# A change to a kernel

A Trainium2 kernel in raw Bass. Each change is traced through the code before it is run; then its result is given, and at the end why.

## The inputs

From the reference program:

~~~python
kernel_name = 'mk_conv_attn_hybrid_d2_conv_nhwc256_r4_432037'
~~~

The reference program's inputs, by name, type and shape:

~~~text
x: float32 [4, 16, 16, 64]
L0_conv_offset_w: float32 [3, 3, 64, 27]
L0_conv_offset_b: float32 [1, 1, 1, 27]
L0_conv_dcn_weight: float32 [64, 64, 3, 3]
L1_attn_w_qkv: float32 [768, 64]
L1_attn_w_out: float32 [64, 256]
L1_attn_b_out: float32 [64]
L1_attn_w1: float32 [256, 64]
L1_attn_wv: float32 [256, 64]
L1_attn_w2: float32 [64, 256]
L1_attn_ln1_g: float32 [64]
L1_attn_ln1_b: float32 [64]
L1_attn_ln2_g: float32 [64]
L1_attn_ln2_b: float32 [64]
L1_ffn_U_i: float32 [64, 64]
L1_ffn_V_i: float32 [64, 64]
L1_ffn_b_i: float32 [64]
L1_ffn_U_f: float32 [64, 64]
L1_ffn_V_f: float32 [64, 64]
L1_ffn_b_f: float32 [64]
L1_ffn_U_c: float32 [64, 64]
L1_ffn_V_c: float32 [64, 64]
L1_ffn_b_c: float32 [64]
L1_ffn_U_o: float32 [64, 64]
L1_ffn_V_o: float32 [64, 64]
L1_ffn_b_o: float32 [64]
~~~

## The kernel

This version passes the check below. Parts that the changes do not touch are left out, as marked.

~~~python
from contextlib import ExitStack
import numpy as np
import concourse.bass as bass
from concourse import mybir
F32 = mybir.dt.float32
BF16 = mybir.dt.bfloat16
ALU = mybir.AluOpType
ACT = mybir.ActivationFunctionType
AX = mybir.AxisListType
P = 128
B, SIDE, C = 4, 16, 64
N = SIDE * SIDE
TAPS = 9
OFFS = 3 * TAPS
OFFS2 = 2 * OFFS
ZC = TAPS * C // 2
HALVES = N // P
NHEADS, HD = 8, 32
HG = NHEADS * HD // P
HPG = NHEADS // HG
DFF = 256
FT = DFF // P
TT = 32
NT = N // TT
STEPS = TT
HC = C // 2
RING = 2 * STEPS
HATS_AT = 3
FIRST = EXP_TABLE = -3
QUERIES = -2
BLOCKS = (-2, -1, 0, 2)
HEADS = (12, 20)
PROJECT = 20
PROJECTED = 21
GELU_TABLE = 20
WIDEN = 22
GELU = 23
NARROW = 24
NORM_1 = 25
NARROWED = 26
NORM_2 = 28
TOKENS = 29
AGGR = (22, 27, 30)
CELL_INPUT = 31
CELL_READY = 32
LEAD = 33
OUT_LAG = 1
GN_EPS = LN_EPS = 1e-5
COLS_LOAD = 4608
COLS_GROUPS = 4096
COLS_LN = 5632
COLS_TURN = 256
COLS_TURNED = 2048
NS_STEP = 650
NS_EARLY = 800
NS_FILL = 215
NS_SCORES, NS_TURN, NS_WEIGH, NS_QUERIES = 535, 274, 260, 480
NS_PROJECT, NS_WIDEN, NS_NARROW, NS_INPUT, NS_PRELOAD, NS_STATES = 430, 545, 420, 160, 800, 210
K_ID, K_PAIR = 0, P
K_BASE = K_PAIR + P
K_GRID = K_BASE + HALVES * TAPS * 2
K_END = K_GRID + SIDE
CW_OW, CW_OB = 0, TAPS * OFFS2
CW_END = CW_OB + 1
AW_QKV, AW_OUT, AW_W1, AW_WV = 0, 768, 768 + HG * C, 768 + HG * C + DFF
AW_W2 = AW_WV + DFF
AW_BO = AW_W2 + FT * C
AW_END = AW_BO + 1
LW_V, LW_U, LW_END = 0, 3 * C, 6 * C
VEC_BO, VEC_G1, VEC_B1, VEC_G2, VEC_B2 = range(5)
def hybrid_kernel(nc, x_fm2, x_fm, conv_w, dcn_w, attn_w, lstm_w, vecs, consts, out):
    ctx = ExitStack()
    with ctx:
        def sb(name, shape, dt=F32):
            return ctx.enter_context(nc.sbuf_tensor(name, shape, dt))
        def bank(name):
            return ctx.enter_context(nc.psum_tensor(name, [P, 512], F32))
        def sem(name):
            return ctx.enter_context(nc.semaphore(name))
        X2 = sb("X2", [P, 2, N])
        X = sb("X", [C, B, N])
        CW = sb("CW", [P, CW_END])
        DW = sb("DW", [P, 2, TAPS * C])
        AW = sb("AW", [P, AW_END])
        LW = sb("LW", [C + 1, LW_END])
        VEC = sb("VEC", [P, 5, C])
        K = sb("K", [P, K_END])
# ... lines 88 to 91 left out
        OW = CW[:, CW_OW:CW_OB].rearrange("p (t o) -> p t o", t=TAPS)
        OB = CW[0:OFFS2, CW_OB:CW_OB + 1]
# ... lines 94 to 99 left out
        XN = sb("XN", [P, 2, SIDE + 2, SIDE + 2])
        XC = sb("XC", [P, 2, N])
        OM = sb("OM", [OFFS2, 2, N])
        POS = sb("POS", [P, 2, B, TAPS, HALVES])
        MK = sb("MK", [P, B, TAPS, HALVES])
        HAT = sb("HAT", [P, 2, B, TAPS, HALVES, SIDE])
        A = sb("A", [P, 4, HALVES, N])
        AT = sb("AT", [P, 4, 2, HALVES, P])
        Z = sb("Z", [P, 2, B, TAPS, C])
# ... lines 109 to 113 left out
        Y = sb("Y", [P, NT, C])
        YB = sb("YB", [P, NT, C])
        TB = sb("TB", [P, NT, C])
        YF = sb("YF", [P, B, N])
        KF = sb("KF", [P, HG, B, N])
        V = sb("V", [P, B, HALVES, NHEADS * HD])
        QB = sb("QB", [P, HG, B, HPG, TT])
        nmax = sb("nmax", [P, 2])
        rinv = sb("rinv", [P, 2])
        E = sb("E", [P, 2, N])
        ET = sb("ET", [P, 2, HALVES, P])
        O = sb("O", [P, HG, TT, B])
        AY = sb("AY", [P, P])
        R1 = sb("R1", [P, C])
        R2 = sb("R2", [P, C])
        X1 = sb("X1", [P, C])
        GE = sb("GE", [P, FT, P])
        FF = sb("FF", [P, FT, P])
# ... lines 132 to 134 left out
        half_neg = sb("half_neg", [P, NT])
        T1 = sb("T1", [P, NT, C])
        LN3 = sb("LN3", [P, C])
        XT = sb("XT", [C + 1, NT, TT, B])
        VW = sb("VW", [P, 3, C])
        UW = sb("UW", [C + 1, 3, C])
        H = sb("H", [P, RING, B])
        SA = sb("SA", [C, 2, B, 3])
        TO = sb("TO", [C, B])
        OUT = sb("OUT", [P, 2, C])
        scrap = sb("scrap", [1, 2 * NT])
        FB = sb("FB", [P, 512], BF16)
# ... lines 147 to 151 left out
        b_t0 = (banks[0], banks[6])
        b_c0, b_c1, b_cs, b_s0, b_s1, b_et, b_pv, b_t = banks
        b_cell = [b_c0, b_c1]
        b_s = [b_s0, b_s1]
        b_v = [b_t, b_c0, b_c1, b_pv]
        rsum = [b_s[i][:, N:N + 1] for i in range(2)]
        CS = b_cs[C:P, 0:3 * B].rearrange("p (b q) -> p b q", q=3)
        TC = b_cs[C:P, 3 * B:4 * B]
# ... lines 160 to 171 left out
        k_mm, k_sb, v_mm, v_sb, yb_done = (sem(n) for n in ("k_mm", "k_sb", "v_mm", "v_sb", "yb_done"))
# ... lines 173 to 175 left out
        y_mm, r_done, ay_done, h_mm, ge_done, ff_done, ff_mm, t_mv, t_rs, t1_done, ln3_done, xt_mm, xt_done = (
            sem(n) for n in ("y_mm", "r_done", "ay_done", "h_mm", "ge_done", "ff_done", "ff_mm", "t_mv",
                             "t_rs", "t1_done", "ln3_done", "xt_mm", "xt_done"))
        x1_norm, x1_gain, x1_done, r2_norm, r2_gain = (sem(n) for n in (
            "x1_norm", "x1_gain", "x1_done", "r2_norm", "r2_gain"))
        st_done = sem("st_done")
        tp_link = sem("tp_link")
# ... lines 183 to 186 left out
        GROUPS = [(b, k) for b in range(B) for k in range(TAPS)]
        UNITS = [(hg, b) for hg in range(HG) for b in range(B)]
        NU = len(UNITS)
        LAST = NT * STEPS
        def start(m):
            return m * STEPS - LEAD
        def at(g):
            return [(m, g - start(m)) for m in range(NT) if FIRST <= g - start(m) < LEAD]
        def leaving(g):
            m, o = divmod(g - OUT_LAG, STEPS)
            return m - 1 if o == 0 and 1 <= m <= NT else None
        VALUES_AT = (QUERIES, QUERIES + 1, 0, 1)
        VALUES_OUT_AT = (QUERIES, QUERIES + 1, 2, 3)
        SCORES_AT = [2 * u for u in range(NU)]
        EXP_AT = [2 * u + 1 for u in range(NU)]
        SUM_AT = [2 * u + 2 for u in range(NU)]
        TURN_AT = [2 * u + 3 for u in range(NU)]
        TURNED_AT = [2 * u + 4 for u in range(NU)]
        WEIGH_AT = [2 * u + 5 for u in range(NU)]
        EVERY = range(start(0) + FIRST, LAST + OUT_LAG + 2)
        def gate_out(m, gate, rows, cols):
            half, place = ((0, 0), (0, P), (C, 0))[gate]
            return b_cell[m % 2][half + rows.start:half + rows.stop, place + cols.start:place + cols.stop]
        @block.sync
        def _(sp):
            sp.dma_start(X2[:], x_fm2).then_inc(ld_x, 16)
            sp.dma_start(CW[:], conv_w).then_inc(ld_cw, 16)
            sp.dma_start(DW[:], dcn_w).then_inc(ld_dw, 16)
            sp.dma_start(AW[:], attn_w).then_inc(ld_aw, 16)
            sp.dma_start(VEC[:], vecs.rearrange("(o v) c -> o v c", o=1).to_broadcast([P, 5, C])).then_inc(ld_v, 16)
            for m in range(NT):
                sp.wait_ge(out_add, m + 1)
                if m >= 1:
                    sp.wait_ge(stored, 16 * m)
                sp.dma_start(out[m], OUT[:, m % 2, :]).then_inc(stored, 16)
            sp.wait_ge(stored, NT * 16)
        @block.gpsimd
        def _(pool):
            def link(ins, n=[0]):
                n[0] += 1
                ins.then_inc(p_link, 1)
                pool.wait_ge(p_link, n[0])
# ... lines 229 to 231 left out
            nc.gpsimd.memset(VW[:], 0.0).then_inc(zeroed, 1)
            nc.gpsimd.memset(XT[:], 1.0).then_inc(zeroed, 1)
            nc.gpsimd.memset(SA[:], 1.0).then_inc(zeroed, 1)
            nc.gpsimd.memset(YF[:], 0.0).then_inc(zeroed, 1)
# ... lines 236 to 239 left out
            pool.wait_ge(gn_var, 1)
            link(nc.gpsimd.tensor_scalar(gvar[:], gvar[:], GN_EPS, None, ALU.add))
            nc.gpsimd.tensor_tensor(grs[:, :, 0], gvar[:, :, 0], half_neg[:, 0:2], ALU.pow).then_inc(gn_rs, 1)
            pool.wait_ge(ld_lw, 16)
            for g, s in ((0, 0.5), (1, 1.0), (2, 0.5)):
                nc.gpsimd.tensor_scalar(VW[0:C, g, :], LW[0:C, LW_V + C * g:LW_V + C * (g + 1)], 0.5 * s, None,
                                        ALU.mult).then_inc(lw_done, 1)
                nc.gpsimd.tensor_scalar(UW[:, g, :], LW[:, LW_U + C * g:LW_U + C * (g + 1)], s, None,
                                        ALU.mult).then_inc(lw_done, 1)
            for i in range(2):
                half = slice(4 * i, 4 * i + 4)
                pool.wait_ge(ln0_mv, 4 * (i + 1))
                link(nc.gpsimd.tensor_scalar(rs0[:, half, 0], mv0[:, half, 1], LN_EPS, None, ALU.add))
                nc.gpsimd.tensor_tensor(rs0[:, half, 0], rs0[:, half, 0], half_neg[:, half], ALU.pow).then_inc(ln0_rs, 1)
            pool.wait_ge(ld_v, 16)
            pool.wait_ge(t0_sb, 2)
            nc.gpsimd.tensor_tensor(TB[:], T0[:], VEC[:, VEC_B2:VEC_B2 + 1, :].to_broadcast([P, NT, C]),
                                    ALU.add).then_inc(yb_done, 1)
            pool.wait_ge(y_done, NT)
            nc.gpsimd.tensor_tensor(YB[:], Y[:], VEC[:, VEC_BO:VEC_BO + 1, :].to_broadcast([P, NT, C]),
                                    ALU.add).then_inc(yb_done, 1)
            def inverse_root(m, j):
                i = 3 * m + j + 1
                pool.wait_ge(t_mv, i)
                nc.gpsimd.tensor_scalar(rs[:, j, :], mv[:, j, 1:2], LN_EPS, None, ALU.add).then_inc(tp_link, 1)
                pool.wait_ge(tp_link, i)
                nc.gpsimd.tensor_tensor(rs[:, j, :], rs[:, j, :], half_neg[:, 0:1], ALU.pow).then_inc(t_rs, 1)
            def normalised(m, u):
                i = NU * m + u
                pool.wait_ge(e_inv, i + 1)
                nc.gpsimd.tensor_scalar(E[:, i % 2, :], E[:, i % 2, :], rinv[:, i % 2:i % 2 + 1], 1.0, ALU.mult, ALU.mult
                                        ).then_inc(e_norm, 1)
            for g in EVERY:
                for m, o in at(g):
                    if m > 0 and o in SUM_AT:
                        normalised(m, SUM_AT.index(o))
                    if o in AGGR:
                        inverse_root(m, AGGR.index(o))
                    if o == NORM_1:
                        pool.wait_ge(x1_norm, m + 1)
                        nc.gpsimd.tensor_tensor(X1[:], X1[:], VEC[:, VEC_G1, :], ALU.mult).then_inc(x1_gain, 1)
                        pool.wait_ge(x1_gain, m + 1)
                        nc.gpsimd.tensor_tensor(X1[:], X1[:], VEC[:, VEC_B1, :], ALU.add).then_inc(x1_done, 1)
                    if o == NORM_2:
                        pool.wait_ge(r2_norm, m + 1)
                        nc.gpsimd.tensor_tensor(R2[:], R2[:], VEC[:, VEC_G2, :], ALU.mult).then_inc(r2_gain, 1)
                        pool.wait_ge(r2_gain, m + 1)
                        nc.gpsimd.tensor_tensor(T1[:, m, :], R2[:], TB[:, m, :], ALU.add).then_inc(t1_done, 1)
        @block.tensor
        def _(pe):
            def fill(cols, idle):
                while cols >= 128:
                    n = min(cols, 512)
                    nc.tensor.matmul(idle[:, 0:n], FB[:, 0:P], FB[:, 0:n], start=True, stop=True)
                    cols -= n
            pe.wait_ge(fb_zero, 1)
            fill(COLS_LOAD, banks[7])
            pe.wait_ge(ld_k, 16)
            pe.wait_ge(gn_sent, 2)
            nc.tensor.matmul(b_misc[:, 0:4], pair, gme[:].rearrange("p j s -> p (j s)"),
                             start=True, stop=True).then_inc(gn_avg, 1)
            fill(COLS_GROUPS, banks[7])
            pe.wait_ge(ld_cw, 16)
            pe.wait_ge(xn_done, 2)
# ... lines 304 to 309 left out
            def z(i):
                b, pt = divmod(i, 2)
                if i >= 3:
                    pe.wait_ge(z_sb, 2 * (i - 2))
                for m in range(2):
                    nc.tensor.matmul(b_z[2 * (i % 3) + m][:, 0:ZC],
                                     XC[:, b // 2, P * pt:P * (pt + 1)], DW[:, b % 2, ZC * m:ZC * (m + 1)],
                                     start=True, stop=True).then_inc(z_mm, 1)
# ... lines 318 to 329 left out
            def turn(g):
                pe.wait_ge(a_done, g + 1)
                if g == 0:
                    pe.wait_ge(dist, 1)
                if g >= 3:
                    pe.wait_ge(at_sb, g - 2)
                for pt in range(2):
                    for h in range(HALVES):
                        q = 2 * pt + h
                        mm = nc.tensor.transpose(b_at[g % 3][:, P * q:P * (q + 1)],
                                                 A[:, g % 4, h, P * pt:P * (pt + 1)], ident)
                mm.then_inc(at_mm, 1)
            def gather(g):
                b, k = GROUPS[g]
                pe.wait_ge(at_sb, g + 1)
                if g == 0:
                    pe.wait_ge(z_sb, 4 * B)
                if k == 0 and b >= 2:
                    pe.wait_ge(t0f_done, 2 * (b - 1))
                for pt in range(2):
                    mm = nc.tensor.matmul(b_cv[b % 2][C * pt:C * (pt + 1), 0:N], Z[:, pt, b, k, :],
                                          AT[:, g % 4, pt, :, :], start=(k == 0), stop=(k == TAPS - 1))
                mm.then_inc(cv_mm, 1)
# ... lines 353 to 358 left out
            for n in range(NT):
                mm = nc.tensor.transpose(b_t0[n // 4][:, C * (n % 4):C * (n % 4 + 1)],
                                         T0F[:, n, :, :].rearrange("p t b -> p (t b)"), ident[0:C, 0:C])
                if n % 4 == 3:
                    mm.then_inc(t0_mm, 1)
            fill(COLS_LN, banks[7])
            for i in range(2):
                for n in range(4 * i, 4 * i + 4):
                    pe.wait_ge(y_done, n + 1)
                    mm = nc.tensor.transpose(banks[1 + i][0:C, P * (n % 4):P * (n % 4 + 1)], Y[:, n, :], ident)
                    fill(COLS_TURN, banks[7])
                mm.then_inc(yt_mm, 1)
            fill(COLS_TURNED, banks[7])
            pe.wait_ge(ld_aw, 16)
            pe.wait_ge(zeroed, 10)
# ... lines 374 to 378 left out
            def values(b):
                if b == 3:
                    pe.wait_ge(k_sb, 4)
                for h in range(HALVES):
                    mm = nc.tensor.matmul(b_v[b][:, 256 * h:256 * (h + 1)], YF[:, b, P * h:P * (h + 1)],
                                          AW[:, AW_QKV + 512:AW_QKV + 768], start=True, stop=True)
                mm.then_inc(v_mm, 1)
            def queries(m):
                if m >= 1:
                    pe.wait_ge(et_sb, NU * m)
                else:
                    pe.wait_ge(k_sb, 3)
                for hg in range(HG):
                    mm = nc.tensor.matmul(b_et[:, P * hg:P * (hg + 1)], AW[:, AW_QKV + P * hg:AW_QKV + P * (hg + 1)],
                                          YF[:, :, TT * m:TT * (m + 1)], start=True, stop=True)
                mm.then_inc(q_mm, 1)
                return NS_QUERIES
            def scores(m, u):
                hg, b = UNITS[u]
                i = NU * m + u
                if b == 0:
                    pe.wait_ge(q_done, NU * m + HPG * (hg + 1))
                if i >= 2:
                    pe.wait_ge(e_inv, i - 1)
                else:
                    pe.wait_ge(k_sb, 4)
                nc.tensor.matmul(b_s[i % 2][:, 0:N], QB[:, hg, b, :, :].rearrange("p h t -> p (h t)"), KF[:, hg, b, :],
                                 start=True, stop=True).then_inc(s_mm, 1)
                return NS_SCORES
            def turn_probs(m, u):
                i = NU * m + u
                if u == 0:
                    pe.wait_ge(q_done, NU * (m + 1))
                elif i >= 1:
                    pe.wait_ge(et_sb, i)
                pe.wait_ge(e_norm, i + 1)
                for h in range(HALVES):
                    mm = nc.tensor.transpose(b_et[:, P * h:P * (h + 1)], E[:, i % 2, P * h:P * (h + 1)], ident)
                mm.then_inc(et_mm, 1)
                return NS_TURN
            def weigh(m, u):
                hg, b = UNITS[u]
                i = NU * m + u
                pe.wait_ge(et_sb, i + 1)
                if i < B:
                    pe.wait_ge(v_sb, B)
                if u == 0 and m >= 1:
                    pe.wait_ge(ff_done, m)
                if u == B:
                    pe.wait_ge(o_done, HG * m + 1)
                for half in range(HALVES):
                    for h in range(HPG):
                        r = slice(HD * h, HD * (h + 1))
                        c = slice(P * hg + HD * h, P * hg + HD * (h + 1))
                        mm = nc.tensor.matmul(b_pv[r, P * hg + TT * b:P * hg + TT * (b + 1)], V[:, b, half, c],
                                              ET[:, i % 2, half, TT * h:TT * (h + 1)], start=(half == 0),
                                              stop=(half == HALVES - 1), skip_group_check=True)
                mm.then_inc(pv_mm, 1)
                return NS_WEIGH
            def project_turned(m):
                pe.wait_ge(o_done, HG * (m + 1))
                if m >= 1:
                    pe.wait_ge(xt_done, m)
                if m >= 2:
                    pe.wait_ge(out_add, m - 1)
                for hg in range(HG):
                    mm = nc.tensor.matmul(b_t[0:C, 0:P], AW[:, AW_OUT + C * hg:AW_OUT + C * (hg + 1)],
                                          O[:, hg, :, :].rearrange("p t b -> p (t b)"), start=(hg == 0), stop=(hg == HG - 1))
                mm.then_inc(yf_mm, 1)
                return NS_PROJECT
            def project(m):
                for hg in range(HG):
                    mm = nc.tensor.matmul(b_pv[:, 0:C], O[:, hg, :, :].rearrange("p t b -> p (t b)"),
                                          AW[:, AW_OUT + C * hg:AW_OUT + C * (hg + 1)], start=(hg == 0), stop=(hg == HG - 1))
                mm.then_inc(y_mm, 1)
                return NS_PROJECT
            def widen(m, part):
                dst = (b_t, b_pv)[part]
                if part == 0:
                    pe.wait_ge(ay_done, m + 1)
                else:
                    pe.wait_ge(r_done, 2 * m + 1)
                for j in range(FT):
                    w = AW_W1 + P * (FT * part + j)
                    mm = nc.tensor.matmul(dst[:, P * j:P * (j + 1)], AW[:, w:w + P], AY[:], start=True, stop=True)
                mm.then_inc(h_mm, 1)
                return NS_WIDEN
            def narrow(m):
                pe.wait_ge(ff_done, m + 1)
                for j in range(FT):
                    mm = nc.tensor.matmul(b_t[:, 0:C], FF[:, j, :], AW[:, AW_W2 + C * j:AW_W2 + C * (j + 1)],
                                          start=(j == 0), stop=(j == FT - 1))
                mm.then_inc(ff_mm, 1)
                return NS_NARROW
            def turn_input(m):
                pe.wait_ge(ln3_done, m + 1)
                nc.tensor.transpose(b_t[0:C, 0:P], LN3[:], ident).then_inc(xt_mm, 1)
                return NS_INPUT
            def turn_states(m):
                pe.wait_ge(h_done, STEPS * (m + 1))
                pe.wait_ge(xt_done, min(m + 2, NT))
                r = slice(STEPS * (m % 2), STEPS * (m % 2) + STEPS)
                nc.tensor.transpose(b_t[:, 0:C], H[0:C, r, :].rearrange("p s b -> p (s b)"), ident[0:C, 0:C]
                                    ).then_inc(out_mm, 1)
                return NS_STATES
            def preload(m):
                pe.wait_ge(xt_done, m + 1)
                if m >= 2:
                    pe.wait_ge(gates, STEPS * (m - 1))
                    pe.wait_ge(o_gate, STEPS * (m - 1))
                else:
                    pe.wait_ge(v_sb, B)
                    pe.wait_ge(lw_done, 6)
                    pe.wait_ge(zeroed, 10)
                for gate in range(3):
                    nc.tensor.matmul(gate_out(m, gate, slice(0, C), slice(0, P)), UW[:, gate, :],
                                     XT[:, m, :, :].rearrange("p s b -> p (s b)"), start=(gate != 1), stop=True,
                                     skip_group_check=True)
                return NS_PRELOAD
            def beside(g):
                ns = 0
                for m, o in at(g):
                    if o == QUERIES:
                        ns += queries(m)
                    if m == 0 and o in VALUES_AT:
                        values(VALUES_AT.index(o))
                    ahead = 2 if m == 0 else 0
                    if o + ahead in SCORES_AT:
                        ns += scores(m, SCORES_AT.index(o + ahead))
                    if o in WEIGH_AT:
                        ns += weigh(m, WEIGH_AT.index(o))
                    if o in TURN_AT:
                        ns += turn_probs(m, TURN_AT.index(o))
                    if o == PROJECT:
                        ns += project_turned(m)
                    if o == PROJECTED:
                        ns += project(m)
                    if o == WIDEN:
                        ns += widen(m, 0)
                    if o == WIDEN + 1:
                        ns += widen(m, 1)
                    if o == NARROW:
                        ns += narrow(m)
                    if o == CELL_INPUT:
                        ns += turn_input(m)
                    if o == CELL_READY:
                        ns += preload(m)
                if leaving(g) is not None:
                    ns += turn_states(leaving(g))
                return ns
            for g in EVERY:
                if 0 <= g < LAST:
                    m, s = divmod(g, STEPS)
                    if g >= 1:
# ... lines 533 to 537 left out
                        if gate == 1:
                            mm.then_inc(ig_mm, 1)
                    mm.then_inc(o_mm, 1)
                ns = beside(g)
                if 0 <= g < LAST - 1:
                    fill(512 * ((NS_STEP - ns) // NS_FILL), b_cell[(m + 1) % 2])
                elif start(0) + PROJECT <= g < -1:
                    fill(512 * (NS_EARLY // NS_FILL), b_cell[1])
        @block.scalar
        def _(act):
            act.dma_start(K[:], consts).then_inc(ld_k, 16)
# ... lines 549 to 555 left out
            def z_out(i):
                b, pt = divmod(i, 2)
                for m in range(2):
                    act.wait_ge(z_mm, 2 * i + m + 1)
                    nc.scalar.copy(Z[:, pt, b, :, :].rearrange("p k f -> p (k f)")[:, ZC * m:ZC * (m + 1)],
                                   b_z[2 * (i % 3) + m][:, 0:ZC]).then_inc(z_sb, 1)
# ... lines 562 to 571 left out
            def hats_abs(b):
                v = HAT[:, :, b, :, :, :].rearrange("p d k h v -> p d (k h v)")
                act.wait_ge(dist, b + 1)
                nc.scalar.activation(v, v, ACT.Abs).then_inc(hat_abs, 1)
            def hats_relu(b):
                v = HAT[:, :, b, :, :, :].rearrange("p d k h v -> p d (k h v)")
                act.wait_ge(hat_abs, b + 1)
                nc.scalar.activation(v, v, ACT.Relu, bias=1.0, scale=-1.0).then_inc(hat_act, 1)
# ... lines 580 to 609 left out
            def blocks(m, part):
                act.wait_ge(q_mm, m + 1)
                if m >= 1:
                    act.wait_ge(s_mm, NU * m)
                hg = part // 2
                for h in range(2 * (part % 2), 2 * (part % 2) + 2):
                    r = slice(HD * h, HD * (h + 1))
                    nc.scalar.mul(QB[r, hg, :, h, :], b_et[r, P * hg:P * (hg + 1)].rearrange("p (b t) -> p b t", b=B),
                                  HD ** -0.5).then_inc(q_done, 1)
            def exponents(m, u):
                i = NU * m + u
                act.wait_ge(s_max, i + 1)
                if i >= 2:
                    act.wait_ge(et_mm, i - 1)
                nc.scalar.activation(E[:, i % 2, :], b_s[i % 2][:, 0:N], ACT.Exp, bias=nmax[:, i % 2:i % 2 + 1],
                                     accum_out=rsum[i % 2]).then_inc(e_done, 1)
            def turned(m, u):
                i = NU * m + u
                act.wait_ge(et_mm, i + 1)
                if i >= 2:
                    act.wait_ge(pv_mm, i - 1)
                nc.scalar.copy(ET[:, i % 2, :, :].rearrange("p h q -> p (h q)"), b_et[:, 0:N]).then_inc(et_sb, 1)
            def table_for(function, place):
                nc.scalar.activation(scrap[:, place:place + 1], half_neg[0:1, 0:1], function)
            def gelu(m):
                act.wait_ge(h_mm, 2 * m + 1)
                nc.scalar.activation(GE[:].rearrange("p j q -> p (j q)"), b_t[:, 0:FT * P], ACT.Gelu).then_inc(ge_done, 1)
            act.wait_ge(zeroed, 10)
            for g in EVERY:
                if 0 <= g < LAST:
                    m, s = divmod(g, STEPS)
                    act.wait_ge(ig_mm, g + 1)
                    nc.scalar.activation(SA[:, 0, :, 1:3].rearrange("p b g -> p g b"),
                                         b_cell[m % 2][0:C, 0:2 * P].rearrange("p (g s b) -> p g s b", g=2, b=B)[:, :, s, :],
                                         ACT.Tanh).then_inc(gates, 1)
                    act.wait_ge(o_mm, g + 1)
# ... lines 646 to 667 left out
        def _(dve):
            def link(ins, n=[0]):
                n[0] += 1
                ins.then_inc(v_link, 1)
                dve.wait_ge(v_link, n[0])
# ... lines 673 to 681 left out
            link(nc.vector.tensor_tensor(gsq[:], gmv[:, :, 0:1], gmv[:, :, 0:1], ALU.mult))
            nc.vector.tensor_tensor(gme[:, :, 1:2], gsq[:], gmv[:, :, 1:2], ALU.add).then_inc(gn_sent, 1)
            dve.wait_ge(gn_avg, 1)
            link(nc.vector.tensor_copy(gmv[:].rearrange("p j s -> p (j s)"), b_misc[:, 0:4]))
# ... lines 686 to 700 left out
            for i in range(4):
# ... lines 702 to 704 left out
                for bb in range(2):
                    ins = nc.vector.tensor_tensor(POS[:, :, 2 * j + bb, :, h].rearrange("p d k -> p k d"),
                                                  src[:, bb], base[:, h], ALU.add)
            link(ins)
            pos = POS[:].rearrange("p d b k h -> p (d b k h)")
            nc.vector.tensor_scalar(MK[:], MK[:], 0.5, 0.5, ALU.mult, ALU.add)
            link(nc.vector.tensor_scalar(pos, pos, 0.0, float(SIDE + 1), ALU.max, ALU.min))
            def distances(b):
                kh = TAPS * HALVES
                p_b = POS[:, :, b, :, :].rearrange("p d k h -> p d (k h)")
                nc.vector.tensor_tensor(HAT[:, :, b, :, :, :].rearrange("p d k h v -> p d (k h) v"),
                                        p_b[:, :, :, None].to_broadcast([P, 2, kh, SIDE]),
                                        grid[:, None, None, :].to_broadcast([P, 2, kh, SIDE]),
                                        ALU.subtract).then_inc(dist, 1)
            def masked(b):
                dve.wait_ge(hat_act, b + 1)
                v = HAT[:, 0, b, :, :, :].rearrange("p k h v -> p (k h) v")
                m = MK[:, b, :, :].rearrange("p k h -> p (k h)")
                link(nc.vector.tensor_tensor(v, v, m[:, :, None].to_broadcast([P, TAPS * HALVES, SIDE]), ALU.mult))
            def sampled(b):
                dve.wait_ge(cv_mm, TAPS * (b + 1))
                if b == 0:
                    dve.wait_ge(ld_x1, 16)
                low, high = (b_cv[b % 2][C * i:C * (i + 1), 0:N].rearrange("p (n t) -> p n t", t=TT) for i in range(2))
                nc.vector.tensor_tensor(T0F[:, :, :, b], low, X[:, b, :].rearrange("p (n t) -> p n t", t=TT), ALU.add
                                        ).then_inc(t0f_done, 1)
                dve.wait_ge(t0f_done, 2 * b + 1)
                nc.vector.tensor_tensor(T0F[:, :, :, b], high, T0F[:, :, :, b], ALU.add).then_inc(t0f_done, 1)
            distances(0)
            distances(1)
            for g, (b, k) in enumerate(GROUPS):
# ... lines 736 to 742 left out
                nc.vector.tensor_tensor(A[:, g % 4, :, :].rearrange("p h (y x) -> p h y x", y=SIDE),
                                        HAT[:, 0, b, k, :, :, None].to_broadcast(sh),
                                        HAT[:, 1, b, k, :, None, :].to_broadcast(sh), ALU.mult).then_inc(a_done, 1)
                if k == 7 and b >= 1:
                    sampled(b - 1)
# ... lines 748 to 767 left out
            def values_out(b):
                dve.wait_ge(v_mm, b + 1)
                nc.vector.tensor_copy(V[:, b, :, :].rearrange("p h d -> p (h d)"), b_v[b][:]).then_inc(v_sb, 1)
            def largest(m, u):
                i = NU * m + u
                dve.wait_ge(s_mm, i + 1)
                nc.vector.tensor_reduce(nmax[:, i % 2:i % 2 + 1], b_s[i % 2][:, 0:N], AX.X, ALU.max, negate=True
                                        ).then_inc(s_max, 1)
            def inverse_sum(m, u):
                i = NU * m + u
                dve.wait_ge(e_done, i + 1)
                if i >= 2:
                    dve.wait_ge(e_norm, i - 1)
                nc.vector.reciprocal(rinv[:, i % 2:i % 2 + 1], rsum[i % 2]).then_inc(e_inv, 1)
            def normalised(m, u):
                i = NU * m + u
                dve.wait_ge(e_inv, i + 1)
                nc.vector.tensor_scalar(E[:, i % 2, :], E[:, i % 2, :], rinv[:, i % 2:i % 2 + 1], None, ALU.mult
                                        ).then_inc(e_norm, 1)
            def heads_out(m, hg):
                dve.wait_ge(pv_mm, NU * m + B * (hg + 1))
                if m >= 1:
                    dve.wait_ge(y_mm, m)
                nc.vector.tensor_copy(O[:, hg, :, :].rearrange("p t b -> p b t"),
                                      b_pv[:, P * hg:P * (hg + 1)].rearrange("p (b t) -> p b t", b=B)).then_inc(o_done, 1)
            def norm_stats(m, j, src):
                nc.vector.bn_stats(st[:, j, :], src).then_inc(st_done, 1)
            def norm_aggr(m, j):
                dve.wait_ge(st_done, 3 * m + j + 1)
                nc.vector.bn_aggr(mv[:, j, :], st[:, j, :]).then_inc(t_mv, 1)
            def norm_apply(m, j, dst, src):
                dve.wait_ge(t_rs, 3 * m + j + 1)
                return nc.vector.tensor_scalar(dst, src, mv[:, j, 0:1], rs[:, j, :], ALU.subtract, ALU.mult)
            def first(g):
                for m, o in at(g):
                    if m == 0 and o in VALUES_OUT_AT[:2]:
                        values_out(VALUES_OUT_AT.index(o))
                    if m == 0 and o == VALUES_OUT_AT[-1] + 3:
                        dve.wait_ge(v_sb, B)
                        nc.vector.memset(CS, 0.0).then_inc(cs_zero, 1)
                    if o in EXP_AT:
                        largest(m, EXP_AT.index(o))
                    if o in HEADS:
                        heads_out(m, HEADS.index(o))
                    if o == PROJECTED:
                        dve.wait_ge(yf_mm, m + 1)
                        nc.vector.tensor_scalar(AY[0:C, :], b_t[0:C, 0:P], AW[0:C, AW_BO:AW_BO + 1], None, ALU.add
                                                ).then_inc(ay_done, 1)
                    if o == AGGR[0]:
                        dve.wait_ge(r_done, 2 * m + 1)
                        norm_stats(m, 0, R1[:])
                    if o == NARROW:
                        dve.wait_ge(ge_done, m + 1)
                        dve.wait_ge(h_mm, 2 * m + 2)
                        nc.vector.tensor_tensor(FF[:].rearrange("p j q -> p (j q)"), b_pv[:, 0:FT * P],
                                                GE[:].rearrange("p j q -> p (j q)"), ALU.mult).then_inc(ff_done, 1)
                    if o == NORM_1:
                        norm_apply(m, 0, X1[:], R1[:]).then_inc(x1_norm, 1)
                    if o == NARROWED:
                        dve.wait_ge(ff_mm, m + 1)
                        dve.wait_ge(x1_done, m + 1)
                        nc.vector.tensor_tensor(R2[:], b_t[:, 0:C], X1[:], ALU.add).then_inc(r_done, 1)
                    if o == AGGR[1]:
                        norm_aggr(m, 1)
                    if o == NORM_2:
                        norm_apply(m, 1, R2[:], R2[:]).then_inc(r2_norm, 1)
                    if o == AGGR[2]:
                        norm_aggr(m, 2)
                    if o == CELL_INPUT:
                        norm_apply(m, 2, LN3[:], T1[:, m, :]).then_inc(ln3_done, 1)
                    if o == CELL_READY:
                        dve.wait_ge(xt_mm, m + 1)
                        nc.vector.tensor_copy(XT[0:C, m, :, :].rearrange("p t b -> p (t b)"), b_t[0:C, 0:P]
                                              ).then_inc(xt_done, 1)
                if leaving(g - 1) is not None:
                    m = leaving(g - 1)
                    dve.wait_ge(out_mm, m + 1)
                    if m >= 2:
                        dve.wait_ge(stored, 16 * (m - 1))
                    nc.vector.scalar_tensor_tensor(out=OUT[:, m % 2, :], in0=b_t[:, 0:C], scalar=0.5, in1=T1[:, m, :],
                                                   op0=ALU.mult, op1=ALU.add).then_inc(out_add, 1)
            def second(g):
                for m, o in at(g):
                    if o == AGGR[0]:
                        norm_aggr(m, 0)
            def third(g):
                for m, o in at(g):
                    if o in SUM_AT:
                        inverse_sum(m, SUM_AT.index(o))
                        if m == 0:
                            normalised(m, SUM_AT.index(o))
                    if o == PROJECTED:
                        dve.wait_ge(y_mm, m + 1)
                        nc.vector.tensor_tensor(R1[:], b_pv[:, 0:C], YB[:, m, :], ALU.add).then_inc(r_done, 1)
                    if o == NARROWED:
                        dve.wait_ge(r_done, 2 * m + 2)
                        norm_stats(m, 1, R2[:])
                    if o == TOKENS:
                        dve.wait_ge(t1_done, m + 1)
                        norm_stats(m, 2, T1[:, m, :])
            for g in EVERY:
                cell_step = 0 <= g < LAST
                first(g)
                if cell_step:
                    if g >= 1:
                        dve.wait_ge(h_done, g)
                    else:
                        dve.wait_ge(cs_zero, 1)
                    nc.vector.scalar_tensor_tensor(out=SA[:, 1, :, 2], in0=H[0:C, (g - 1) % RING, :], scalar=0.5,
                                                   in1=CS[:, :, 2], op0=ALU.mult, op1=ALU.mult).then_inc(u_done, 1)
                second(g)
                if cell_step:
                    dve.wait_ge(gates, g + 1)
                    dve.wait_ge(u_done, g + 1)
                    nc.vector.tensor_tensor_scan(CS.rearrange("p b q -> p (b q)"),
                                                 SA[:, 0, :, :].rearrange("p b q -> p (b q)"),
                                                 SA[:, 1, :, :].rearrange("p b q -> p (b q)"), 0.0,
                                                 op0=ALU.mult, op1=ALU.add).then_inc(cell, 1)
                third(g)
                if cell_step:
                    dve.wait_ge(tanh_c, g + 1)
                    dve.wait_ge(o_gate, g + 1)
                    if g % STEPS == 0 and g >= RING:
                        dve.wait_ge(out_mm, g // STEPS - 1)
                    nc.vector.scalar_tensor_tensor(out=H[0:C, g % RING, :], in0=TO[:], scalar=1.0, in1=TC,
                                                   op0=ALU.add, op1=ALU.mult).then_inc(h_done, 1)
def shape_constants():
    k = np.zeros((P, K_END), np.float32)
    p = np.arange(P)
    k[p, K_ID + p] = 1.0
    k[:, K_PAIR:K_PAIR + P] = np.where(p[:, None] // 2 == p[None, :] // 2, 0.5, 0.0)
    base = np.zeros((P, HALVES, TAPS, 2), np.float32)
    for h in range(HALVES):
# ... lines 901 to 904 left out
    k[:, K_GRID:K_GRID + SIDE] = np.arange(1, SIDE + 1)
    return k
def packed(i):
    f = {n: np.asarray(a) for n, a in i.items()}
# ... lines 909 to 938 left out
    a["consts"] = shape_constants()
    return a
def kernel(**inputs):
    import concourse.bacc as _bacc
    from concourse.bass_utils import run_bass_kernel_spmd as _run
    nc = _bacc.Bacc("TRN2", target_bir_lowering=False, num_devices=1)
    arrays = packed(inputs)
    args = [nc.dram_tensor(f"in_{n}", a.shape, F32, kind="ExternalInput").ap() for n, a in arrays.items()]
    out = nc.dram_tensor("out_0_dram", (NT, P, C), F32, kind="ExternalOutput").ap()
    hybrid_kernel(nc, *args, out)
    r = _run(nc, [{f"in_{n}": a for n, a in arrays.items()}], core_ids=[0])
    tiles = r.results[0]["out_0_dram"].reshape(NT, TT, B, C)
    return tiles.transpose(2, 0, 1, 3).reshape(B, SIDE, SIDE, C)
~~~

## The check

Each version is built for the chip and then run in the instruction-level simulator with its race detector on. The run must end, and the outputs must be finite and agree with the reference within bounds. A version can fail by a data race, a semaphore race, a deadlock, NaN or inf, wrong values, a read of memory that it has not written, or a refusal by the build. The simulator fills memory that was never written with NaN and refuses most reads of bytes that still belong to an earlier tile.

## Change 1, to the kernel above

~~~diff
--- before.py
+++ after.py
@@ -30,20 +30,19 @@
 QUERIES = -2
 BLOCKS = (-2, -1, 0, 2)
 HEADS = (12, 20)
+GELU_TABLE = 19
 PROJECT = 20
 PROJECTED = 21
-GELU_TABLE = 20
 WIDEN = 22
 GELU = 23
 NARROW = 24
-NORM_1 = 25
-NARROWED = 26
-NORM_2 = 28
-TOKENS = 29
-AGGR = (22, 27, 30)
-CELL_INPUT = 31
-CELL_READY = 32
-LEAD = 33
+NARROWED = 25
+STATS = (22, 25, 28)
+AGGR = (23, 26, 28)
+NORM = (24, 27, 29)
+CELL_INPUT = 30
+CELL_READY = 31
+LEAD = 32
 OUT_LAG = 1
 GN_EPS = LN_EPS = 1e-5
 COLS_LOAD = 4608
@@ -51,11 +50,12 @@
 COLS_LN = 5632
 COLS_TURN = 256
 COLS_TURNED = 2048
-NS_STEP = 650
-NS_EARLY = 800
-NS_FILL = 215
-NS_SCORES, NS_TURN, NS_WEIGH, NS_QUERIES = 535, 274, 260, 480
-NS_PROJECT, NS_WIDEN, NS_NARROW, NS_INPUT, NS_PRELOAD, NS_STATES = 430, 545, 420, 160, 800, 210
+NS_STEP = 820
+NS_FILL = 54
+MOST = 3 * 512
+COLS_EARLY = 512
+NS_SCORES, NS_TURN, NS_WEIGH, NS_QUERIES = 535, 274, 290, 480
+NS_PROJECT, NS_WIDEN, NS_NARROW, NS_INPUT, NS_PRELOAD, NS_STATES = 430, 545, 420, 140, 600, 210
 K_ID, K_PAIR = 0, P
 K_BASE = K_PAIR + P
 K_GRID = K_BASE + HALVES * TAPS * 2
@@ -275,12 +275,12 @@
                         normalised(m, SUM_AT.index(o))
                     if o in AGGR:
                         inverse_root(m, AGGR.index(o))
-                    if o == NORM_1:
+                    if o == NORM[0]:
                         pool.wait_ge(x1_norm, m + 1)
                         nc.gpsimd.tensor_tensor(X1[:], X1[:], VEC[:, VEC_G1, :], ALU.mult).then_inc(x1_gain, 1)
                         pool.wait_ge(x1_gain, m + 1)
                         nc.gpsimd.tensor_tensor(X1[:], X1[:], VEC[:, VEC_B1, :], ALU.add).then_inc(x1_done, 1)
-                    if o == NORM_2:
+                    if o == NORM[1]:
                         pool.wait_ge(r2_norm, m + 1)
                         nc.gpsimd.tensor_tensor(R2[:], R2[:], VEC[:, VEC_G2, :], ALU.mult).then_inc(r2_gain, 1)
                         pool.wait_ge(r2_gain, m + 1)
@@ -392,7 +392,6 @@
                     mm = nc.tensor.matmul(b_et[:, P * hg:P * (hg + 1)], AW[:, AW_QKV + P * hg:AW_QKV + P * (hg + 1)],
                                           YF[:, :, TT * m:TT * (m + 1)], start=True, stop=True)
                 mm.then_inc(q_mm, 1)
-                return NS_QUERIES
             def scores(m, u):
                 hg, b = UNITS[u]
                 i = NU * m + u
@@ -404,7 +403,6 @@
                     pe.wait_ge(k_sb, 4)
                 nc.tensor.matmul(b_s[i % 2][:, 0:N], QB[:, hg, b, :, :].rearrange("p h t -> p (h t)"), KF[:, hg, b, :],
                                  start=True, stop=True).then_inc(s_mm, 1)
-                return NS_SCORES
             def turn_probs(m, u):
                 i = NU * m + u
                 if u == 0:
@@ -415,7 +413,6 @@
                 for h in range(HALVES):
                     mm = nc.tensor.transpose(b_et[:, P * h:P * (h + 1)], E[:, i % 2, P * h:P * (h + 1)], ident)
                 mm.then_inc(et_mm, 1)
-                return NS_TURN
             def weigh(m, u):
                 hg, b = UNITS[u]
                 i = NU * m + u
@@ -434,7 +431,6 @@
                                               ET[:, i % 2, half, TT * h:TT * (h + 1)], start=(half == 0),
                                               stop=(half == HALVES - 1), skip_group_check=True)
                 mm.then_inc(pv_mm, 1)
-                return NS_WEIGH
             def project_turned(m):
                 pe.wait_ge(o_done, HG * (m + 1))
                 if m >= 1:
@@ -445,13 +441,11 @@
                     mm = nc.tensor.matmul(b_t[0:C, 0:P], AW[:, AW_OUT + C * hg:AW_OUT + C * (hg + 1)],
                                           O[:, hg, :, :].rearrange("p t b -> p (t b)"), start=(hg == 0), stop=(hg == HG - 1))
                 mm.then_inc(yf_mm, 1)
-                return NS_PROJECT
             def project(m):
                 for hg in range(HG):
                     mm = nc.tensor.matmul(b_pv[:, 0:C], O[:, hg, :, :].rearrange("p t b -> p (t b)"),
                                           AW[:, AW_OUT + C * hg:AW_OUT + C * (hg + 1)], start=(hg == 0), stop=(hg == HG - 1))
                 mm.then_inc(y_mm, 1)
-                return NS_PROJECT
             def widen(m, part):
                 dst = (b_t, b_pv)[part]
                 if part == 0:
@@ -462,25 +456,21 @@
                     w = AW_W1 + P * (FT * part + j)
                     mm = nc.tensor.matmul(dst[:, P * j:P * (j + 1)], AW[:, w:w + P], AY[:], start=True, stop=True)
                 mm.then_inc(h_mm, 1)
-                return NS_WIDEN
             def narrow(m):
                 pe.wait_ge(ff_done, m + 1)
                 for j in range(FT):
                     mm = nc.tensor.matmul(b_t[:, 0:C], FF[:, j, :], AW[:, AW_W2 + C * j:AW_W2 + C * (j + 1)],
                                           start=(j == 0), stop=(j == FT - 1))
                 mm.then_inc(ff_mm, 1)
-                return NS_NARROW
             def turn_input(m):
                 pe.wait_ge(ln3_done, m + 1)
                 nc.tensor.transpose(b_t[0:C, 0:P], LN3[:], ident).then_inc(xt_mm, 1)
-                return NS_INPUT
             def turn_states(m):
                 pe.wait_ge(h_done, STEPS * (m + 1))
                 pe.wait_ge(xt_done, min(m + 2, NT))
                 r = slice(STEPS * (m % 2), STEPS * (m % 2) + STEPS)
                 nc.tensor.transpose(b_t[:, 0:C], H[0:C, r, :].rearrange("p s b -> p (s b)"), ident[0:C, 0:C]
                                     ).then_inc(out_mm, 1)
-                return NS_STATES
             def preload(m):
                 pe.wait_ge(xt_done, m + 1)
                 if m >= 2:
@@ -494,38 +484,43 @@
                     nc.tensor.matmul(gate_out(m, gate, slice(0, C), slice(0, P)), UW[:, gate, :],
                                      XT[:, m, :, :].rearrange("p s b -> p (s b)"), start=(gate != 1), stop=True,
                                      skip_group_check=True)
-                return NS_PRELOAD
-            def beside(g):
+            def planned(g):
                 ns = 0
                 for m, o in at(g):
+                    ns += NS_QUERIES * (o == QUERIES) + NS_SCORES * (o in SCORES_AT) + NS_WEIGH * (o in WEIGH_AT)
+                    ns += NS_TURN * (o in TURN_AT) + NS_PROJECT * (o in (PROJECT, PROJECTED))
+                    ns += NS_WIDEN * (o in (WIDEN, WIDEN + 1)) + NS_NARROW * (o == NARROW)
+                    ns += NS_INPUT * (o == CELL_INPUT) + NS_PRELOAD * (o == CELL_READY)
+                return ns + NS_STATES * (leaving(g) is not None)
+            def beside(g):
+                for m, o in at(g):
+                    if o == CELL_INPUT:
+                        turn_input(m)
+                    if o == CELL_READY:
+                        preload(m)
                     if o == QUERIES:
-                        ns += queries(m)
+                        queries(m)
                     if m == 0 and o in VALUES_AT:
                         values(VALUES_AT.index(o))
                     ahead = 2 if m == 0 else 0
                     if o + ahead in SCORES_AT:
-                        ns += scores(m, SCORES_AT.index(o + ahead))
+                        scores(m, SCORES_AT.index(o + ahead))
                     if o in WEIGH_AT:
-                        ns += weigh(m, WEIGH_AT.index(o))
+                        weigh(m, WEIGH_AT.index(o))
                     if o in TURN_AT:
-                        ns += turn_probs(m, TURN_AT.index(o))
+                        turn_probs(m, TURN_AT.index(o))
                     if o == PROJECT:
-                        ns += project_turned(m)
+                        project_turned(m)
                     if o == PROJECTED:
-                        ns += project(m)
+                        project(m)
                     if o == WIDEN:
-                        ns += widen(m, 0)
+                        widen(m, 0)
                     if o == WIDEN + 1:
-                        ns += widen(m, 1)
+                        widen(m, 1)
                     if o == NARROW:
-                        ns += narrow(m)
-                    if o == CELL_INPUT:
-                        ns += turn_input(m)
-                    if o == CELL_READY:
-                        ns += preload(m)
+                        narrow(m)
                 if leaving(g) is not None:
-                    ns += turn_states(leaving(g))
-                return ns
+                    turn_states(leaving(g))
             for g in EVERY:
                 if 0 <= g < LAST:
                     m, s = divmod(g, STEPS)
@@ -538,11 +533,11 @@
                         if gate == 1:
                             mm.then_inc(ig_mm, 1)
                     mm.then_inc(o_mm, 1)
-                ns = beside(g)
-                if 0 <= g < LAST - 1:
-                    fill(512 * ((NS_STEP - ns) // NS_FILL), b_cell[(m + 1) % 2])
-                elif start(0) + PROJECT <= g < -1:
-                    fill(512 * (NS_EARLY // NS_FILL), b_cell[1])
+                    if g < LAST - 1:
+                        fill(min(MOST, P * ((NS_STEP - planned(g)) // NS_FILL)), b_cell[(m + 1) % 2])
+                elif start(0) + WEIGH_AT[0] < g < start(0) + CELL_READY:
+                    fill(COLS_EARLY, b_cell[1])
+                beside(g)
         @block.scalar
         def _(act):
             act.dma_start(K[:], consts).then_inc(ld_k, 16)
@@ -798,7 +793,7 @@
             def norm_apply(m, j, dst, src):
                 dve.wait_ge(t_rs, 3 * m + j + 1)
                 return nc.vector.tensor_scalar(dst, src, mv[:, j, 0:1], rs[:, j, :], ALU.subtract, ALU.mult)
-            def first(g):
+            def beside_gates(g):
                 for m, o in at(g):
                     if m == 0 and o in VALUES_OUT_AT[:2]:
                         values_out(VALUES_OUT_AT.index(o))
@@ -813,32 +808,29 @@
                         dve.wait_ge(yf_mm, m + 1)
                         nc.vector.tensor_scalar(AY[0:C, :], b_t[0:C, 0:P], AW[0:C, AW_BO:AW_BO + 1], None, ALU.add
                                                 ).then_inc(ay_done, 1)
+                    if o == WIDEN:
+                        dve.wait_ge(y_mm, m + 1)
+                        nc.vector.tensor_tensor(R1[:], b_pv[:, 0:C], YB[:, m, :], ALU.add).then_inc(r_done, 1)
                     if o == AGGR[0]:
-                        dve.wait_ge(r_done, 2 * m + 1)
-                        norm_stats(m, 0, R1[:])
+                        norm_aggr(m, 0)
+                    if o == NORM[0]:
+                        norm_apply(m, 0, X1[:], R1[:]).then_inc(x1_norm, 1)
                     if o == NARROW:
                         dve.wait_ge(ge_done, m + 1)
                         dve.wait_ge(h_mm, 2 * m + 2)
                         nc.vector.tensor_tensor(FF[:].rearrange("p j q -> p (j q)"), b_pv[:, 0:FT * P],
                                                 GE[:].rearrange("p j q -> p (j q)"), ALU.mult).then_inc(ff_done, 1)
-                    if o == NORM_1:
-                        norm_apply(m, 0, X1[:], R1[:]).then_inc(x1_norm, 1)
                     if o == NARROWED:
                         dve.wait_ge(ff_mm, m + 1)
                         dve.wait_ge(x1_done, m + 1)
                         nc.vector.tensor_tensor(R2[:], b_t[:, 0:C], X1[:], ALU.add).then_inc(r_done, 1)
                     if o == AGGR[1]:
                         norm_aggr(m, 1)
-                    if o == NORM_2:
+                    if o == NORM[1]:
                         norm_apply(m, 1, R2[:], R2[:]).then_inc(r2_norm, 1)
-                    if o == AGGR[2]:
-                        norm_aggr(m, 2)
-                    if o == CELL_INPUT:
-                        norm_apply(m, 2, LN3[:], T1[:, m, :]).then_inc(ln3_done, 1)
-                    if o == CELL_READY:
-                        dve.wait_ge(xt_mm, m + 1)
-                        nc.vector.tensor_copy(XT[0:C, m, :, :].rearrange("p t b -> p (t b)"), b_t[0:C, 0:P]
-                                              ).then_inc(xt_done, 1)
+                    if o == STATS[2]:
+                        dve.wait_ge(t1_done, m + 1)
+                        norm_stats(m, 2, T1[:, m, :])
                 if leaving(g - 1) is not None:
                     m = leaving(g - 1)
                     dve.wait_ge(out_mm, m + 1)
@@ -846,28 +838,28 @@
                         dve.wait_ge(stored, 16 * (m - 1))
                     nc.vector.scalar_tensor_tensor(out=OUT[:, m % 2, :], in0=b_t[:, 0:C], scalar=0.5, in1=T1[:, m, :],
                                                    op0=ALU.mult, op1=ALU.add).then_inc(out_add, 1)
-            def second(g):
-                for m, o in at(g):
-                    if o == AGGR[0]:
-                        norm_aggr(m, 0)
-            def third(g):
+            def beside_tanh(g):
                 for m, o in at(g):
                     if o in SUM_AT:
                         inverse_sum(m, SUM_AT.index(o))
                         if m == 0:
                             normalised(m, SUM_AT.index(o))
-                    if o == PROJECTED:
-                        dve.wait_ge(y_mm, m + 1)
-                        nc.vector.tensor_tensor(R1[:], b_pv[:, 0:C], YB[:, m, :], ALU.add).then_inc(r_done, 1)
-                    if o == NARROWED:
+                    if o == STATS[0]:
+                        dve.wait_ge(r_done, 2 * m + 1)
+                        norm_stats(m, 0, R1[:])
+                    if o == STATS[1]:
                         dve.wait_ge(r_done, 2 * m + 2)
                         norm_stats(m, 1, R2[:])
-                    if o == TOKENS:
-                        dve.wait_ge(t1_done, m + 1)
-                        norm_stats(m, 2, T1[:, m, :])
+                    if o == AGGR[2]:
+                        norm_aggr(m, 2)
+                    if o == NORM[2]:
+                        norm_apply(m, 2, LN3[:], T1[:, m, :]).then_inc(ln3_done, 1)
+                    if o == CELL_INPUT:
+                        dve.wait_ge(xt_mm, m + 1)
+                        nc.vector.tensor_copy(XT[0:C, m, :, :].rearrange("p t b -> p (t b)"), b_t[0:C, 0:P]
+                                              ).then_inc(xt_done, 1)
             for g in EVERY:
                 cell_step = 0 <= g < LAST
-                first(g)
                 if cell_step:
                     if g >= 1:
                         dve.wait_ge(h_done, g)
@@ -875,7 +867,7 @@
                         dve.wait_ge(cs_zero, 1)
                     nc.vector.scalar_tensor_tensor(out=SA[:, 1, :, 2], in0=H[0:C, (g - 1) % RING, :], scalar=0.5,
                                                    in1=CS[:, :, 2], op0=ALU.mult, op1=ALU.mult).then_inc(u_done, 1)
-                second(g)
+                beside_gates(g)
                 if cell_step:
                     dve.wait_ge(gates, g + 1)
                     dve.wait_ge(u_done, g + 1)
@@ -883,7 +875,7 @@
                                                  SA[:, 0, :, :].rearrange("p b q -> p (b q)"),
                                                  SA[:, 1, :, :].rearrange("p b q -> p (b q)"), 0.0,
                                                  op0=ALU.mult, op1=ALU.add).then_inc(cell, 1)
-                third(g)
+                beside_tanh(g)
                 if cell_step:
                     dve.wait_ge(tanh_c, g + 1)
                     dve.wait_ge(o_gate, g + 1)
~~~

### Trace

1. The hunks, in order.
- Constants: `GELU_TABLE` 20 to 19; `NORM_1`, `NORM_2` and `TOKENS` become `STATS = (22, 25, 28)`, `AGGR = (23, 26, 28)` and `NORM = (24, 27, 29)`; `NARROWED` 25; `CELL_INPUT` 30, `CELL_READY` 31, `LEAD` 32. Fill constants change.
- GpSimd: X1 and R2 work keyed on `NORM[0]` and `NORM[1]`.
- TensorE: duration returns replaced by `planned`; `turn_input` and `preload` move to the front of `beside`; `fill` now precedes `beside`; the early fill covers more steps (b_c1).
- VectorE: `first`/`second`/`third` become `beside_gates` (after the u product) and `beside_tanh` (after the scan). R1 sum moves to offset 22; stats, aggregates, LN3 and XT copy are re-placed (b_pv, b_t, st_done, t_mv, t_rs, r_done, ln3_done, xt_done).

2. Which iterations carry which offsets? `start(m)` is now 32m-32. Tile 0 runs g=-35..-1, tile 1 g=-3..31, tile 7 g=189..223. Offsets 29, 30, 31 of tile m coincide with -3, -2, -1 of tile m+1, and `at` yields tile m first. `EVERY` is range(-35, 259), so the last `turn_states(7)` at g=257 and its OUT sum at g=258 are both visited. No tile loses an offset, since the largest used is 31 and the bound is `< LEAD`.

3. Is the norm chain consistent between VectorE and GpSimd? For tile m: R1 at 22 raises r_done to 2m+1; `norm_stats(m, 0)` in `beside_tanh` waits for it, and st_done becomes 3m+1. At 23 `norm_aggr(m, 0)` waits st_done 3m+1 and raises t_mv; GpSimd `inverse_root(m, 0)` waits t_mv 3m+1. At 24 `norm_apply` waits t_rs 3m+1, and GpSimd then makes x1_done m+1. At 25 R2 waits ff_mm and x1_done, giving r_done 2m+2, then stats 1. At 26 aggregate 1, at 27 apply 1 and GpSimd's T1 sum. At 28 `beside_gates` waits t1_done and runs stats 2 (st_done 3m+3), and `beside_tanh` of the same g aggregates with exactly that wait. At 29 LN3 waits t_rs 3m+3. For m=0 the counts are 1, 2, 3; for m=4 13, 14, 15; for m=7 22, 23, 24. `AGGR.index` returns 0, 1, 2. The counts match.

4. Are same-engine reads after writes covered? The Trainium skill's VectorE page says the drain does not make these safe without a semaphore. R1, R2, st, mv and T1 each have the waits above. The X1 path goes through GpSimd's `x1_gain` wait. Overwrites in the next tile: R1(m+1) comes after x1_done m+1 was waited for, R2(m+1) after t1_done, X1(m+1) after r_done, and LN3(m+1) after xt_mm m+1. Closed.

5. Does the new R1 place collide in b_pv? PE `project(m)` at 21 follows `o_done, HG * (m + 1)`, waited for in `project_turned`. R1 at 22 waits `y_mm, m + 1`. `widen(m, 1)` at 23 waits `r_done, 2 * m + 1`, and FF at 24 waits `h_mm, 2 * m + 2`. `weigh(m+1, 0)` waits ff_done m+1. Every writer/reader turn in this bank is separated.

6. And b_t? `project_turned` at 20, AY at 21, `widen` 0 at 22 after ay_done, gelu at 23, `narrow` at 24 after ff_done (which follows ge_done), R2 at 25. `turn_input` at 30 waits ln3_done, which descends from R2. The XT copy waits xt_mm. `turn_states(M-1)` at g=32M+1 waits xt_done M+1, raised at g=32M-2. Its OUT read is at g=32M+2, and `project_turned(M+1)` at g=32M+20 waits `out_add, m - 1`, which is M. At the end, `turn_states(7)` waits h_done 256, and VectorE waits for out_add's producer earlier in its queue. Tile 0 starts with values(0) in this bank, whose readout is covered by v_sb 4 before the first weigh. Closed.

7. Can the wider early fill destroy values(2) in b_c1? The condition `start(0) + WEIGH_AT[0] < g < start(0) + CELL_READY` gives g=-26..-2. At g=-27 `weigh(0, 0)` has executed `pe.wait_ge(v_sb, B)` on the same queue, so all four readouts are done. `preload(0)` writes b_c0 at g=-1, where no fill runs.

8. Does a fill erase preloaded gates? During tile m's steps the target is `b_cell[(m + 1) % 2]`. `preload(m + 1)` comes at g=32m+31. There planned is 600, (820-600)//54=4, so 512 columns are filled into that same bank. The fill is now issued before `beside`, hence before the preload. The PSUM page says matmuls land in issue order. The preload's gate 0 and gate 2 use start, clearing the has_written bits of quadrants 0-63 and 64-127; gate 1 then overwrites at columns 128 on. From g=32(m+1) the fill turns to the other bank, so the preload survives. At g=31, 63 and 223 this holds; at g=255 `g < LAST - 1` stops it.

9. May the fill at g=32m collide with ScalarE reading the previous tile's gates? The recurrent product needs H of step g-1, whose producer waits `tanh_c` and `o_gate`; the PE wait itself is left out. The fill still follows those step matmuls. Placing it before `beside` removes no visible guard: at g=32m, `beside` held only unit work for b_s, b_et or b_pv. Negative counts fail `cols >= 128`; the top is 1536 columns in slices of 512.

10. Preload order: `preload(m)` at g=32m-1 waits xt_done m+1, raised at offset 30 and g=32m-2. It waits gates and o_gate 32(m-1), the last step of tile m-2 in that bank. The step at g=32m comes next.

11. Can the moved waits form a cycle? VectorE at g runs u (h_done g, its own), then `beside_gates`. At 24 it needs h_mm 2m+2 and ge_done, from PE and ScalarE at 23. PE at 24 issues the step matmuls first, then waits ff_done, which needs neither gates nor h_done of g+1. At 25 ff_mm comes from PE's previous iteration. At 30 VectorE's `beside_tanh` waits xt_mm; PE reaches `turn_input` after step g, needing only ln3_done from g-1. `queries(m+1)` stands behind it, and ScalarE's blocks wait on q_mm without a loop back. At 28-29 GpSimd needs only earlier VectorE work. `largest`, now after u, needs scores from g-1. No cycle appears among the printed waits.

12. Attention buffers: E, ET, QB, nmax, rsum keep their offsets and waits. `queries(m+1)` at tile m's 30 waits et_sb 8(m+1), reached at 18. H ring: at g=64 the wait out_mm 1 is met by `turn_states(0)` at g=33. The ScalarE table preload at 19 lies after the last exponent at 15; its call lines are left out.

13. No new tensor, dtype or partition pattern is introduced, and each moved operand keeps its engine. The riskiest new access is the 512-column fill into the bank about to be preloaded at g=32m+31, closed by `fill(...)` standing before `beside(g)`. The early b_c1 fill is closed by `pe.wait_ge(v_sb, B)`. The forecast is a pass, with a residue for the left-out ScalarE dispatch.

Verdict before the run: it passes the check (chance of passing: 88 in 100).

### Result

The version passed the check. It also gave the right result on a Trainium2 chip.

## Why change 1 passed

A near version failed with a data race:

~~~text
PsumBankConflict: PSUM bank conflict (core 0): PE WRITE(bank1) and the earlier Activation READ(bank1) both use PSUM bank 1, partitions 0-31, and nothing orders them: the earlier instruction is Activation instruction #90 and engine PE is only synchronized with Activation instructions through #89.
Prior Instruction I-4647 : ACT TensorCopy wait:S[v_mm]>=3 out=[dt.float32@V_set+1024:[[2048, 128], [1, 512]]] in=[dt.float32@bank1_set:[[512, 128], [1, 512]]]  update:S[v_sb]++1
[cut]
~~~

From that version to this one:

~~~diff
--- before.py
+++ after.py
@@ -536,5 +536,5 @@
                     if g < LAST - 1:
                         fill(min(MOST, P * ((NS_STEP - planned(g)) // NS_FILL)), b_cell[(m + 1) % 2])
-                elif start(0) + 4 <= g < start(0) + CELL_READY:
+                elif start(0) + WEIGH_AT[0] < g < start(0) + CELL_READY:
                     fill(COLS_EARLY, b_cell[1])
                 beside(g)
~~~

The easiest place to break was the earlier start of the dummy fills in `b_c1`, which is `banks[1]` and also holds `values(2)` through `b_v`. With `start(0)` = -32, `values(2)` is issued at g=-32. `weigh(0, 0)` runs at g=-27 and executes `pe.wait_ge(v_sb, B)`, with B=4. The condition `start(0) + WEIGH_AT[0] < g` gives -27 < g, so the first early fill is at g=-26, behind that wait on the same queue. All four value readouts are then complete.

The near version used `start(0) + 4 <= g`. Its fills at g=-28 and g=-27 both precede the wait, because `fill` stands before `beside(g)`. The message names a PE write to bank1 against the Activation copy out of bank1 that waits for v_mm at 3 and increments v_sb. That is the readout of `values(2)`. PE was synchronized with Activation only through #89, and the copy is #90.

The deciding rule comes from the PSUM page and the message: two engines may not touch one bank and quadrant unordered, whatever the data are worth. The page adds that on trn2 the hardware does not arbitrate but raises an error, and colliding reads mostly get wrong data. The near version on a chip: not run.

The trace in hindsight. Step 7 decided it: it names b_c1, `values(2)`, the range g=-26..-2 and the wait at g=-27, all of which recount correctly.

Step 11 is inexact in "needs scores from g-1": for tile 0, `ahead = 2` puts `scores` at offset 2u-2 while `largest` runs at 2u+1, so they come from g-3. The order is unaffected.

Step 6 is inexact where it says that VectorE "waits for out_add's producer": VectorE has no wait on `out_add`. The OUT sum of tile 6, at g=226, stands in the VectorE queue before the product at g=255 that raises h_done to 256, and `turn_states(7)` waits for that count. The bank's order is unaffected.

Step 9 rested partly on the left-out PE waits before the recurrent matmuls, and step 12 on the left-out table call. The pass settles both for this program, and the chip run gave the right result as well. The other recounts hold, among them 512 columns at g=32m+31 and the last `TURNED_AT` offset, where `et_sb` reaches 8(m+1), at 18.

To carry over. When filler matmuls are started earlier or moved ahead of other work in the loop body, find every earlier tenant of their PSUM bank and check that the first fill follows, on the TensorE queue, a wait that covers the last readout of that bank.
